# A change to a kernel

A Trainium2 kernel in raw Bass. Each change is traced through the code before it is run; then its result is given, and at the end why.

## The inputs

From the reference program:

~~~python
kernel_name = 'mk_vit_tower_d1_tok_img256_r4_a581df'
~~~

The reference program's inputs, by name, type and shape:

~~~text
x: float32 [16, 3, 224, 224]
L0_tok_W_embed: float32 [192, 64]
L0_tok_b_embed: float32 [64]
L0_tok_W_gcn: float32 [3, 64, 64]
L0_tok_b_gcn: float32 [3, 64]
L0_tok_W_out: float32 [64, 64]
L0_tok_b_out: float32 [64]
L0_tok_edge_index: int32 [2, 3024]
L0_attn_Win: float32 [64, 64]
L0_attn_bin_: float32 [64]
L0_attn_Wout: float32 [64, 64]
L0_attn_bout: float32 [64]
L0_attn_A: float32 [4, 64, 64]
L0_attn_Bm: float32 [4, 64, 64]
L0_attn_Cm: float32 [4, 64, 64]
L0_attn_Dm: float32 [4, 64, 64]
L0_ffn_attention_mask: float32 [8, 1, 1, 1024]
L0_ffn_wr: float32 [64, 1]
L0_ffn_br: float32 [1]
L0_ffn_w1: float32 [64, 256]
L0_ffn_b1: float32 [256]
L0_ffn_w2: float32 [256, 64]
L0_ffn_b2: float32 [64]
~~~

## The kernel

This version passes the check below. Parts that the changes do not touch are left out, as marked.

~~~python
from contextlib import ExitStack
import concourse.bass as bass
from concourse import mybir
F32 = mybir.dt.float32
BF16 = mybir.dt.bfloat16
I32 = mybir.dt.int32
ALU = mybir.AluOpType
ACT = mybir.ActivationFunctionType
AX = mybir.AxisListType
NB = 16
NP = NB // 2
HP = NP // 2
GRID = 28
N = GRID * GRID
TT = 112
NT = N // TT
HN = N // 2
CH = 64
LC = 28
NCH = N // LC
NG = 3
NL = 4
NE = 4 * GRID * (GRID - 1)
EC = 28
EP = NE // EC
ZW = 3 * LC + 4
QB = CH + 1
LEVELS = 5
KK = N // 2 - 1
UNITS = 2 * NT
EPS = 1e-5
RADIX = [29, 26, 23, 20, 17, 14, 11, 8, 5, 2, 0]
BW = TT + 2 * GRID
YB0 = 4
HALVES = 2 * NP
GH = GRID // 2
CHECK = 2
LATE = NP - 2
FIRST = 3
STEPS = 2 * NL
ORDER = {(4, 1): (5, 0), (5, 0): (4, 1)}
DVE_N = 5
def tower(nc, x, w_embed, b_embed, w_gcn, b_gcn, w_tok, b_tok, edges, w_in, b_in, w_out, b_out,
          A, B, C, D, wr, br, w1, b1, w2, b2,
          c_ident, c_tri, c_sum, c_pos, c_digit, c_edges, c_band, c_deg, out):
    ctx = ExitStack()
    with ctx:
        def sb(name, shape, dt=F32):
            return ctx.enter_context(nc.sbuf_tensor(name, shape, dt))
        def sem(name):
            return ctx.enter_context(nc.semaphore(name))
        PS = ctx.enter_context(nc.psum_tensor("PS", [128, 8, 512], F32))
        TOK = NT * NB * CH
        UC = sb("UC", [128, NP, N])
        UCF = UC[:, :, :].rearrange("p g n -> p (g n)")
        BIG = sb("BIG", [128, 2 * TOK])
        T = BIG[0:TT, 0:TOK].rearrange("p (k b c) -> p k b c", k=NT, b=NB)
        RES = BIG[0:TT, TOK:].rearrange("p (k b c) -> p k b c", k=NT, b=NB)
        HW = BIG[0:TT, 0:TOK].rearrange("p (k g m) -> p k g m", k=NT, g=NP)
        XP = BIG[0:84, 0:7168].rearrange("p (s g q) -> p s g q", s=4, g=GH)
        IOTA = BIG[:, 0:N]
        EF = BIG[0:EP, N:N + 2 * EC].rearrange("p (s j) -> p s j", s=2)
        CM = sb("CM", [128, NT * N])
        ADJ = CM[0:TT, :].rearrange("p (k n) -> p k n", k=NT)
        RW = CM[:, 0:LC * 128].rearrange("p (q n) -> p q n", q=LC)
        QC = (LC + 1) * QB
        Q = [BIG[0:CH, TOK + QC * l:TOK + QC * l + QC].rearrange("p (q c) -> p q c", c=QB) for l in range(NL - 1)]
        Q.append(CM[0:CH, 3328:3328 + QC].rearrange("p (q c) -> p q c", c=QB))
        r0 = TOK + 3 * QC
        PNN = BIG[0:CH, r0:r0 + 512].rearrange("p (l c) -> p l c", l=NL)
        tri_f = BIG[0:TT, r0 + 1024:r0 + 1024 + TT]
        EI = BIG[0:EP, r0 + 1136:r0 + 1192].bitcast(I32)
        EC_GRID = BIG[0:EP, r0 + 1192:r0 + 1248].bitcast(I32)
        PAR = CM[0:CH, 0:2048].rearrange("p (m l c) -> p m l c", m=4, l=NL)
        WIO = CM[0:CH, 2048:2304].rearrange("p (m c) -> p m c", m=2)
        PP = CM[0:CH, 2304:3328].rearrange("p (t k l c) -> p t k l c", t=2, k=2, l=NL)
        WOT = CM[0:CH, 3328 + QC:3328 + QC + 64]
        XS = sb("XS", [128, 2 * 2 * 1792])
        XIN = XS[0:84, :].rearrange("p (s w) -> p s w", s=2)
        AGG = XS[:, 0:2 * N].rearrange("p (s n) -> p s n", s=2)
        RZ = XS[:, 0:LC * ZW].rearrange("p (q z) -> p q z", q=LC)
        HID = XS[:, 0:8 * N].rearrange("p (s c n) -> p s c n", s=2, c=4)
        few = XS[0:TT, 8 * N:8 * N + TT].rearrange("p (k b) -> p k b", k=NT)
        XTB = sb("XTB", [128, 2 * 3 * HN])
        XT = XTB[:, :].rearrange("p (s c g i) -> p s c g i", s=2, c=3, g=GH)
        ONE = XTB[:, :].bitcast(BF16)
        EYEW = ONE[0:TT, 0:2 * N]
        OSRC = ONE[0:EP, 2 * N:4 * N].rearrange("p (s n) -> p s n", s=2)
        ODST = ONE[0:EP, 4 * N:4 * N + 2 * HN].rearrange("p (s n) -> p s n", s=2)
        DIAG = XTB[0:TT, 0:N].rearrange("p (k t) -> p k t", k=NT)
        GEL = XTB[0:TT, 0:1024].rearrange("p (s c) -> p s c", s=2)
        R = sb("R", [128, NL, LC, QB])
        RF = R[:, :, :, :].rearrange("p l q c -> p (l q c)")
        W1 = RF[:, 0:512].rearrange("p (q m) -> p q m", q=4)
        W2 = RF[:, 512:1024].rearrange("p (q m) -> p q m", q=4)
        WR = RF[:, 1024:2048].rearrange("p (g d b) -> p g d b", g=NP, d=8)
        SWS = sb("SWS", [128, NL, LEVELS, 128])
        SWD = sb("SWD", [128, NL, 2, CH])
        SWO = sb("SWO", [128, NL, 64])
        POS = sb("POS", [128, N])
        ST = POS[0:TT, 0:672].rearrange("p (h u s) -> p h u s", h=2, s=6)
        IDENT = sb("IDENT", [128, 128])
        II = sb("II", [64, 128])
        CEN = sb("CEN", [64, 128])
        TRI = sb("TRI", [TT, 2 * TT], BF16)
        SUMM = sb("SUMM", [128, 129])
        DIG = sb("DIG", [128, len(RADIX)], I32)
        ONES = sb("ONES", [128, 129])
        BAND = sb("BAND", [TT, BW])
        WE = sb("WE", [128, 3, 128])
        WG = sb("WG", [128, NG, 128])
        WL = sb("WL", [128, 3, 128])
        BIAS = sb("BIAS", [128, 10])
        BROW = sb("BROW", [TT, 5, CH])
        DG = sb("DG", [TT, 4, NT])
        DROW = sb("DROW", [128, N])
        NE_ = sb("NE_", [EP, 2])
        FLAG = sb("FLAG", [1, 1], I32)
        LNS = sb("LNS", [TT, 6, 56])
        MEAN = sb("MEAN", [TT, 2, 56])
        RSTD = sb("RSTD", [TT, 2, 56])
        SC = sb("SC", [128, 2, HP, LC + 1])
        SX = sb("SX", [128, HP, LC])
        ZS = sb("ZS", [64, 2, HP * LC])
        ZT = sb("ZT", [TT, 2, NT, 8])
        EJ = sb("EJ", [64, 4, TT])
        WROW = CM[:, 0:N]
        JUNK = CM[:, N:2 * N]
        GTR = CM[0:NB, 2 * N:3 * N]
        EQR = CM[0:NB, 3 * N:4 * N]
        KEY = sb("KEY", [128, 4], I32)
        CNT = sb("CNT", [128, 2])
        PREF = sb("PREF", [128, 2], I32)
        WTOK = sb("WTOK", [TT, NT, NB])
        GEB = sb("GEB", [TT, 2, NT, NB], BF16)
        GSUM = sb("GSUM", [TT, NB])
        GSB = sb("GSB", [TT, NB], BF16)
        WM = sb("WM", [TT, NT, NB])
        first_in = sem("first_in")
        emb_in = sem("emb_in")
        graph_in = sem("graph_in")
        par_in = sem("par_in")
        wts_in = sem("wts_in")
        late_in = sem("late_in")
        mlp_in = sem("mlp_in")
        wr_set = sem("wr_set")
        zeroed = sem("zeroed")
        x_in = [sem("x_in0"), sem("x_in1")]
        perm_a = sem("perm_a")
        perm_p = sem("perm_p")
        flag_mm = sem("flag_mm")
        flag_set = sem("flag_set")
        pre_mm = sem("pre_mm")
        pre_ev = sem("pre_ev")
        eye_set = sem("eye_set")
        hot = sem("hot")
# ... lines 157 to 159 left out
        dg_set = sem("dg_set")
# ... lines 161 to 166 left out
        emb_t = sem("emb_t")
        emb_tv = sem("emb_tv")
# ... lines 169 to 211 left out
        def bank():
            return PS[:, 4 + len(prep) % 4, :]
        def product(mms, copies, after):
            prep.append((mms, copies, after))
            return len(prep) - 1
        def level():
            level_end.append(len(prep))
            return len(prep) - 1
        def layers(ap):
            return ap.rearrange("p (l c) -> p l c", l=NL)
        def blocks(dst, src):
            return [(dst(slice(64 * a, 64 * a + 64), a), src(slice(64 * a, 64 * a + 64))) for a in range(2)]
        def build_prep():
# ... lines 225 to 240 left out
            while m < LC + 1:
# ... lines 242 to 256 left out
                if w <= 7:
                    level()
                last = len(prep) - 1
                turn = 1 - turn
                m *= 2
# ... lines 262 to 282 left out
                    c = bank()
                    o = c[:, 0:7 * QB].rearrange("p (q c) -> p q c", q=7)
                    product([(o, PAR[:, 1, l, :], Q[l][:, q:q + 7, :])], [(R[:, l, q:q + 7, :], o)], powers)
                last = level()
        build_prep()
        NPREP = len(prep)
        def prep_level(i):
            lo = level_end[i - 1] if 0 < i <= len(level_end) else 0
            if i >= len(level_end):
                return range(0)
            return range(lo, level_end[i])
        x_v = x.rearrange("b c (g i) w -> b (c g) (i w)", i=8)
        out_v = out.rearrange("b (k p) c -> p k b c", p=TT)
        halves = [slice(0, 64), slice(64, 128)]
        emb_loads = [(WE[s, :, s], w_embed.rearrange("(c q) m -> q c m", c=3)) for s in halves]
        emb_loads += [(BIAS[s, 0:1], b_embed.unsqueeze(1)) for s in halves] + [(POS[:, :], c_pos)]
        graph_loads = [
            (EI, edges.rearrange("s (p j) -> p s j", p=EP)), (EC_GRID, c_edges.rearrange("s (p j) -> p s j", p=EP)),
            (DG[:, 0, :], c_deg), (BAND[:, :], c_band),
        ]
        par_loads = [(PAR[:, m, :, 64 * a:64 * a + 64], w.rearrange("l n c -> n l c"))
                     for m, w, n in ((0, A, 1), (1, B, 2), (2, C, 1), (3, D, 2)) for a in range(n)]
        par_loads += [(WIO[:, j, 64 * a:64 * a + 64], w) for j, w in enumerate((w_in, w_out)) for a in range(2)]
        wts_loads = []
        for s in halves:
            wts_loads += [
                (WG[s, :, s], w_gcn.rearrange("l c m -> c l m")), (BIAS[s, 1:4], b_gcn.rearrange("l c -> c l")),
                (WL[s, 0, s], w_tok), (BIAS[s, 4:8], b1.rearrange("(q c) -> c q", c=64)), (BIAS[s, 9:10], wr),
            ]
        late_loads = [
            (tri_f, c_tri), (SUMM[:, :], c_sum), (DIG[:, :], c_digit),
            (BROW[:, 0, :], b_tok.partition_broadcast(TT)), (BROW[:, 1, :], b_in.partition_broadcast(TT)),
            (BROW[:, 2, :], b_out.partition_broadcast(TT)), (BROW[:, 3, :], b2.partition_broadcast(TT)),
            (BROW[:, 4, :], b2.partition_broadcast(TT)),
            (BIAS[:, 8:9], br.partition_broadcast(128)),
        ]
        def turned(r, h):
            if r < 2:
                return (2 * h + r) * NT
            q, h = ORDER.get((r - 1, h), (r - 1, h))
            return (q + 1) * UNITS + h * NT
        def normed(eng, q, h, k):
            q, h = ORDER.get((q, h), (q, h))
            if k < DVE_N:
                eng.wait_ge(t_ready, (2 * q + h) * DVE_N + k + 1)
            else:
                eng.wait_ge(t_ready_p, (2 * q + h) * (NT - DVE_N) + k - DVE_N + 1)
        ACT_E, POOL_E = [0, 1, 2], [3]
        def permuted(eng, e):
            n = e // 4
            if e % 4 in ACT_E:
                eng.wait_ge(perm_a, len(ACT_E) * n + ACT_E.index(e % 4) + 1)
            else:
                eng.wait_ge(perm_p, n + 1)
        def permute(eng, copy, e, done):
            g = e // 2
            eng.wait_ge(x_in[g % 2], 32 * (g // 2 + 1))
            if e >= 4:
                eng.wait_ge(emb_t, 3 * (e - 3))
            src = XIN[:, g % 2, :].rearrange("p (a g j) -> p g a j", a=16, g=GRID)
            copy(XP[:, e % 4, :, :].rearrange("p g (a j) -> p g a j", a=16),
                 src[:, GH * (e % 2):GH * (e % 2) + GH]).then_inc(done, 1)
        @block.sync
        def _(sp):
            def load_pair(g):
                for a in range(2):
                    sp.dma_start(XIN[:, g % 2, a * 1792:a * 1792 + 1792], x_v[2 * g + a]).then_inc(x_in[g % 2], 16)
            sp.dma_start(IDENT[:, :], c_ident).then_inc(first_in, 16)
            load_pair(0)
            sp.wait_ge(zeroed, 1)
            for dst, src in emb_loads:
                sp.dma_start(dst, src, allow_slow_non_contiguous=True).then_inc(emb_in, 16)
            for dst, src in par_loads[0:6]:
                sp.dma_start(dst, src).then_inc(par_in, 16)
            load_pair(1)
            for dst, src in par_loads[6:]:
                sp.dma_start(dst, src).then_inc(par_in, 16)
            for dst, src in graph_loads:
                sp.dma_start(dst, src).then_inc(graph_in, 16)
            sp.wait_ge(zeroed, 2)
            for dst, src in wts_loads:
                sp.dma_start(dst, src, allow_slow_non_contiguous=True).then_inc(wts_in, 16)
            for g in range(2, NP):
                permuted(sp, 2 * g - 4)
                permuted(sp, 2 * g - 3)
                load_pair(g)
            for l in range(NL):
                if l > 0:
                    sp.wait_ge(sconv_mm, 2 * l)
                else:
                    sp.wait_ge(zeroed, 3)
                    sp.wait_ge(pre_ev, NPREP)
                for a, s in enumerate(halves):
                    sp.dma_start(RW[s, :, 64 * a:64 * a + 64], R[s, l, :, 0:CH]).then_inc(taps_in, 16)
            sp.wait_ge(zeroed, 4)
            for s in halves:
                sp.dma_start(W1[s, :, s], w1.rearrange("c (q m) -> c q m", m=64)).then_inc(mlp_in, 16)
                sp.dma_start(W2[s, :, s], w2.rearrange("(q c) m -> c q m", c=64)).then_inc(mlp_in, 16)
            for g in range(LATE):
                sp.wait_ge(o_done, g + 1)
                for a in range(2):
                    sp.dma_start(out_v[:, :, 2 * g + a, :], T[:, :, 2 * g + a, :]).then_inc(stored, 16)
            for g in range(LATE, NP):
                for s in range(2):
                    sp.wait_ge(o_done, LATE + 2 * (g - LATE) + s + 1)
                    for a in range(2):
                        k = slice(4 * s, 4 if s == 0 else NT)
                        sp.dma_start(out_v[:, k, 2 * g + a, :], T[:, k, 2 * g + a, :]).then_inc(stored, 16)
            sp.wait_ge(stored, 16 * (NB + 2 * (NP - LATE)))
        @block.tensor
        def _(pe):
            mm = nc.tensor.matmul
            SXF = SX[:, :, :].rearrange("p g c -> p (g c)")
            def degree_rows(after):
                pe.wait_ge(dg_set, after)
                for k in range(NT):
                    last = mm(PS[:, 6 + k // 4, TT * (k % 4):TT * (k % 4) + TT], ONES[0:TT, 0:128], DIAG[:, k, :],
                              start=True, stop=True)
                last.then_inc(row_mm, 1)
            def grid_check(done):
                pe.wait_ge(pre_ev, done)
                pe.wait_ge(flag_mm, 1)
                mm(PS[0:1, 5, 0:1], ONES[0:EP, 0:1], NE_[:, 0:1], start=True, stop=True).then_inc(flag_mm, 1)
                degree_rows(1)
                pe.wait_ge(row_ev, 1)
                pe.wait_ge(flag_set, 1)
            def patches(e):
                permuted(pe, e)
                if e == 0:
                    pe.wait_ge(first_in, 16)
                for q in range(3):
                    if e > 0:
                        if q == 1:
                            pe.wait_ge(emb_tw, e)
                        else:
                            pe.wait_ge(emb_tv, 2 * e - 1 + q // 2)
                    for t in range(5 if q < 2 else 4):
                        last = nc.tensor.transpose(PS[:, q, 84 * t:84 * t + 84], XP[:, e % 4, 5 * q + t, :], IDENT[0:84, 0:84])
                    last.then_inc(emb_t, 1)
            def embed(e):
                pe.wait_ge(emb_tv, 2 * e + 2)
                pe.wait_ge(emb_tw, e + 1)
                if e > 0:
                    pe.wait_ge(emb_ev, e)
                for c in range(3):
                    last = mm(PS[:, 3, 0:HN], WE[:, c, :], XT[:, e % 2, c, :, :], start=(c == 0), stop=(c == 2))
                last.then_inc(emb_mm, 1)
            def prepare(i):
                for n in prep_level(i):
                    mms, _, after = prep[n]
                    need = max(after, n - 4)
                    if need >= 0:
                        pe.wait_ge(pre_ev, need + 1)
                    for o, lhsT, rhs in mms:
                        last = mm(o, lhsT, rhs, start=True, stop=True)
                    last.then_inc(pre_mm, 1)
            patches(0)
            pe.wait_ge(emb_in, 16 * len(emb_loads))
            for e in range(HALVES):
                if e + 1 < HALVES:
                    patches(e + 1)
                embed(e)
                if e == 0:
                    pe.wait_ge(par_in, 16 * len(par_loads))
                    pe.wait_ge(zeroed, 2)
                prepare(e)
                if e == CHECK:
                    grid_check(level_end[e])
            for i in range(HALVES, len(level_end)):
                prepare(i)
            pe.wait_ge(emb_ev, HALVES)
            pe.wait_ge(pre_ev, NPREP)
            pe.wait_ge(wts_in, 16 * len(wts_loads))
            pe.wait_ge(graph_in, 16 * len(graph_loads))
            other_graph = nc.tensor.value_load(FLAG[0:1, 0:1], min_val=0, max_val=2 * NE)
            with nc.tensor.If(other_graph > 0):
                pe.wait_ge(eye_set, 1)
                for s in range(2):
# ... lines 461 to 467 left out
                    with nc.tensor.Fori(0, EC // 2) as c:
                        for j in range(2):
                            pe.wait_ge(hot, c * 2 + (s * EC + j + 1))
                            for k in range(NT):
                                last = mm(PS[0:TT, k, 0:HN], OSRC[:, j, TT * k:TT * k + TT], ODST[:, j, :],
# ... lines 473 to 512 left out
            def token_major(n, h, k, w):
                for g in range(HP):
                    last = mm(PS[0:TT, n % 2, 128 * g:128 * g + 128], UC[:, HP * h + g, TT * k:TT * k + TT],
                              w, start=True, stop=True)
                last.then_inc(tok_mm, 1)
            def h1_units(h, k0, k1):
                for k in range(k0, k1):
                    n = h * UNITS + k
                    pe.wait_ge(h_ready, (NG - 1) * NP + HP * (h + 1))
                    if n >= 2:
                        pe.wait_ge(tok_ev, n - 1)
                    token_major(n, h, k, WL[:, 0, :])
            def last_aggregates(sparse):
                aggregate(NG - 1, sparse, 0, HP)
                for i in range(HP):
                    h1_units(0, 2 * i, min(2 * i + 2, NT))
                    aggregate(NG - 1, sparse, HP + i, HP + i + 1)
# ... lines 530 to 557 left out
            def win_units(h):
                for k in range(NT):
                    n = h * UNITS + NT + k
                    pe.wait_ge(uc_ready, turned(0, h) + k + 1)
                    pe.wait_ge(tok_ev, n - 1)
                    token_major(n, h, k, WL[:, 1, :])
            def mixer_input(h):
                transposes(0, h)
                win_units(h)
                transposes(1, h)
# ... lines 568 to 580 left out
            def output_taps(s, p0, p1):
                l, h = s // 2, s % 2
                for p in range(p0, min(p1, LC)):
                    if p == 0:
                        pe.wait_ge(toep, l + 1)
                        if s > 1:
                            pe.wait_ge(zt_ev, s - 1)
                    last = mm(PS[0:64, 4 + h, 0:TT], RZ[:, p, 0:64], UCF[:, HP * N * h + LC - 1 - p:HP * N * (h + 1):LC],
                              start=(p == 0), stop=(p == LC - 1))
                    if p == LC - 1:
                        last.then_inc(zconv_mm, 1)
            def scan(s, r):
                sh = 1 << (r - 1)
                pe.wait_ge(scan_ev, (LEVELS + 1) * s + r)
                o = PS[:, 6 + r % 2, 0:TT].rearrange("p (g c) -> p g c", g=HP)
                mm(o, IDENT[:, :], SC[:, (r - 1) % 2, :, 1:LC + 1], start=True, stop=True)
                mm(o[:, :, sh:LC], SWS[:, s // 2, r - 1, :], SC[:, (r - 1) % 2, :, 1:LC + 1 - sh],
                   start=False, stop=True, skip_group_check=True).then_inc(scan_mm, 1)
            def z_states(s):
                pe.wait_ge(scan_ev, (LEVELS + 1) * (s + 1))
                mm(PS[0:64, 4 + s % 2, 0:TT], SWO[:, s // 2, :], SXF, start=False, stop=True,
                   skip_group_check=True).then_inc(z_mm, 1)
            def z_tokens(s):
                pe.wait_ge(z_ev, s + 1)
                zv = ZS[:, :, :].rearrange("p a (g k c) -> p c k g a", g=HP, c=4)
                for c in range(4):
                    last = mm(PS[0:TT, 4 + s % 2, 128:128 + 8 * NT], EJ[:, c, :], zv[:, c], start=(c == 0), stop=(c == 3))
                last.then_inc(zt_mm, 1)
            def advance(s):
                for r in range(1, LEVELS + 1):
                    output_taps(s, 6 * r - 6, 6 * r)
                    scan(s, r)
                z_states(s)
                z_tokens(s)
            def direct(s, k):
                l, h = s // 2, s % 2
                n = 2 * UNITS + s * NT + k
                pe.wait_ge(tok_ev, n - 1)
                token_major(n, h, k, SWD[:, l, :, :])
            def project(h, k):
                w = h * NT + k
                pe.wait_ge(uc_ready, turned(5, h) + k + 1)
                if w >= 2:
                    pe.wait_ge(w_ev, w - 1)
                if h == 1:
                    pe.wait_ge(uc_ready, turned(5, h) + NT)
                for g in range(HP):
                    last = mm(PS[0:TT, 6 + w % 2, 128 * g:128 * g + 128], UC[:, HP * h + g, TT * k:TT * k + TT],
                              WL[:, 2, :], start=True, stop=True)
                last.then_inc(w_mm, 1)
# ... lines 631 to 649 left out
            def radix(r):
                pe.wait_ge(cnt_rd, r + 1)
                mm(PS[:, 7, 0:1], SUMM[:, 0:128], CNT[:, 1:2], start=True, stop=True).then_inc(rad_mm, 1)
            def masks():
                pe.wait_ge(msk_rd, 1)
# ... lines 655 to 666 left out
                mm(o, TRI[:, TT:2 * TT], GSB[:, :].unsqueeze(1).broadcast_to([TT, NT, NB]), start=False, stop=True,
                   skip_group_check=True).then_inc(msk_mm, 1)
            def up(g, q):
                for s in range(2):
                    n = 8 * g + 2 * q + s
                    if n >= 4:
                        pe.wait_ge(f_ev, n - 3)
                    else:
                        pe.wait_ge(tok_ev, 6 * UNITS)
                    mm(PS[:, n % 4, 0:HN], W1[:, q, :], UC[:, g, HN * s:HN * s + HN],
                       start=True, stop=True).then_inc(f_mm, 1)
            def down(g, s):
                n = 2 * g + s
                pe.wait_ge(f_ev, 8 * g + 8)
                if n >= 2:
                    pe.wait_ge(y_ev, n if g == LATE else n - 1)
                for k in range(4 * s, min(4 * s + 4, NT)):
                    for q in range(4):
                        last = mm(PS[0:TT, YB0 + s, 128 * (k - 4 * s):128 * (k - 4 * s) + 128],
                                  HID[:, g % 2, q, TT * k:TT * k + TT], W2[:, q, :], start=(q == 0), stop=(q == 3))
                last.then_inc(y_mm, 1)
            def pair(g, part):
                if part < 2:
                    up(g, 2 * part)
                    up(g, 2 * part + 1)
                else:
                    down(g, part - 2)
# ... lines 694 to 707 left out
                for g in range(NP):
                    last = mm(PS[:, 6 + s, 0:HN], WR[:, g, :, :].rearrange("p d b -> p (d b)"), UC[:, g, HN * s:HN * s + HN],
                              start=(g == 0), stop=(g == NP - 1))
            last.then_inc(r_mm, 1)
            r = 0
            for g in range(FIRST, NP):
                for part in range(4):
                    pair(g, part)
                    if r < len(RADIX):
                        radix(r)
                    elif r == len(RADIX):
                        masks()
                    r += 1
        @block.scalar
        def _(act):
            for e in range(-2, HALVES):
                if e + 2 < HALVES and (e + 2) % 4 in ACT_E:
                    permute(act, nc.scalar.copy, e + 2, perm_a)
                if e < 0:
                    continue
                if e >= 2:
                    act.wait_ge(emb_mm, e - 1)
                for q in (0, 2):
                    act.wait_ge(emb_t, 3 * e + q + 1)
                    n = 5 if q < 2 else 4
                    nc.scalar.copy(XT[:, e % 2, :, 5 * q:5 * q + n, :],
                                   PS[:, q, 0:84 * n].rearrange("p (g c i) -> p c g i", g=n, c=3)).then_inc(emb_tv, 1)
            act.wait_ge(wts_in, 16 * len(wts_loads))
            for l in range(NG):
                for g in range(NP):
                    n = l * NP + g
                    act.wait_ge(agg_sc, n + 1)
                    nc.scalar.activation(UC[:, g, :], AGG[:, n % 2, :], ACT.Relu,
                                         bias=BIAS[:, 1 + l:2 + l]).then_inc(h_ready, 1)
            def to_uc(r, h, k0=0, k1=NT):
                for k in range(k0, k1):
                    n = turned(r, h) + k
                    act.wait_ge(tp_mm, n + 1)
                    nc.scalar.copy(UC[:, HP * h:HP * h + HP, TT * k:TT * k + TT],
                                   PS[:, (6 if r >= 5 and h == 1 else 2) + n % 2, 0:HP * TT].rearrange("p (g t) -> p g t", g=HP))\
                        .then_inc(uc_ready, 1)
            to_uc(0, 0)
            to_uc(1, 0)
            def scan(s, r):
                if r == 0:
                    act.wait_ge(sconv_mm, s + 1)
                else:
                    act.wait_ge(scan_mm, LEVELS * s + r)
                src = PS[:, 6 + r % 2, 0:TT].rearrange("p (g c) -> p g c", g=HP)
                if r < LEVELS:
                    nc.scalar.copy(SC[:, r % 2, :, 1:LC + 1], src).then_inc(scan_ev, 1)
                else:
                    nc.scalar.copy(SX[:, :, 1:LC], src[:, :, 0:LC - 1]).then_inc(scan_ev, 1)
            def z_out(s):
                act.wait_ge(z_mm, s + 1)
                for a in range(2):
                    rows = slice(32 * a, 32 * a + 32)
                    ins = nc.scalar.copy(ZS[rows, a, :], PS[rows, 4 + s % 2, 0:TT])
                ins.then_inc(z_ev, 1)
            def z_tokens(s):
                act.wait_ge(zt_mm, s + 1)
                if s > 1:
                    act.wait_ge(tok_ev, 2 * UNITS + (s - 1) * NT)
                nc.scalar.copy(ZT[:, s % 2, :, :].rearrange("p k b -> p (k b)"),
                               PS[0:TT, 4 + s % 2, 128:128 + 8 * NT]).then_inc(zt_ev, 1)
            def advance(s):
                for r in range(LEVELS + 1):
                    scan(s, r)
                z_out(s)
                z_tokens(s)
            def gelu(s, k):
                n = 2 * UNITS + s * NT + k
                u = s * NT + k
                act.wait_ge(tok_mm, n + 1)
                if u >= 2:
                    act.wait_ge(gel_used, u - 1)
                for b in range(8):
                    ins = nc.scalar.activation(GEL[:, n % 2, CH * b:CH * b + CH], PS[0:TT, n % 2, CH * b:CH * b + CH],
                                               ACT.Gelu, bias=ZT[:, s % 2, k, b:b + 1])
                ins.then_inc(tok_ev, 1)
            act.wait_ge(zeroed, 3)
            advance(0)
            to_uc(0, 1)
            to_uc(1, 1)
            for s in range(STEPS):
                act.wait_ge(zt_ev, s + 1)
                for k in range(NT):
                    gelu(s, k)
                    if s > 0 and k < 3:
                        to_uc((s - 1) // 2 + 2, (s - 1) % 2, (0, 2, 5)[k], (2, 5, NT)[k])
                if s + 1 < STEPS:
                    advance(s + 1)
            def mlp_gelu(g):
                if g >= 2:
                    act.wait_ge(y_mm, 2 * g - 2)
                for q in range(4):
                    for s in range(2):
                        n = 8 * g + 2 * q + s
                        act.wait_ge(f_mm, n + 1)
                        nc.scalar.activation(HID[:, g % 2, q, HN * s:HN * s + HN], PS[:, n % 4, 0:HN],
                                             ACT.Gelu_apprx_tanh, bias=BIAS[:, 4 + q:5 + q]).then_inc(f_ev, 1)
            def y_out(g, s):
                nk, k0 = (4 if s == 0 else 3), 4 * s
                act.wait_ge(y_mm, 2 * g + s + 1)
                if s == 0:
                    act.wait_ge(res_b, 3 + g // HP)
                nc.scalar.copy(T[:, k0:k0 + nk, 2 * g:2 * g + 2, :].rearrange("p k a c -> p k (a c)"),
                               PS[0:TT, YB0 + s, 0:128 * nk].rearrange("p (k m) -> p k m", k=nk)).then_inc(y_ev, 1)
            to_uc(6, 0)
# ... lines 817 to 822 left out
                    y_out(g, 1)
                if g == 0:
                    to_uc(5, 1)
        @block.gpsimd
        def _(pool):
            chain = [0]
            def link(ins):
                chain[0] += 1
                ins.then_inc(pool_ch, 1)
                pool.wait_ge(pool_ch, chain[0])
            g_ = nc.gpsimd
            g_.memset(WE[:, :, :], 0.0)
            g_.memset(BIAS[:, :], 0.0).then_inc(zeroed, 1)
            g_.memset(ONES[:, 0:128], 1.0)
            g_.memset(ONES[:, 128:129], 1.0 / CH)
            pool.wait_ge(first_in, 16)
            g_.tensor_copy(II[:, 0:64], IDENT[0:64, 0:64])
            g_.tensor_copy(II[:, 64:128], IDENT[0:64, 0:64])
            for a in range(2):
                g_.tensor_scalar(CEN[:, 64 * a:64 * a + 64], IDENT[0:64, 0:64], -1.0 / CH, None, ALU.add)
            for l in range(NL):
                g_.tensor_copy(Q[l][:, 0, 0:CH], IDENT[0:64, 0:64])
            g_.memset(WG[:, :, :], 0.0)
            g_.memset(WL[:, :, :], 0.0)
            g_.memset(SWD[:, :, :, :], 0.0)
            g_.memset(SWO[:, :, :], 0.0)
            link(g_.memset(SWS[:, :, :, :], 0.0))
            g_.memset(TRI[:, TT:2 * TT], 1.0).then_inc(zeroed, 1)
            pool.wait_ge(zeroed, 2)
            for dst, src in late_loads:
                pool.dma_start(dst, src).then_inc(late_in, 16)
            def mixer_tables():
                g_.memset(SX[:, :, :], 0.0)
                link(g_.memset(SC[:, :, :, :], 0.0))
                g_.memset(ZS[:, :, :], 0.0)
                link(g_.memset(EJ[:, :, :], 0.0))
                for a in range(2):
                    rows = slice(32 * a, 32 * a + LC)
                    link(g_.tensor_copy(EJ[rows, :, :].rearrange("p c (d j) -> p (c d) j", j=LC)[:, 0:16:5, :],
                                        IDENT[rows, rows].unsqueeze(1).broadcast_to([LC, 4, LC])))
            for e in range(HALVES):
                if e % 4 in POOL_E:
                    permute(pool, g_.tensor_copy, e, perm_p)
                if e == 3:
                    pool.wait_ge(perm_p, 1)
                    mixer_tables()
                    pool.wait_ge(late_in, 16 * len(late_loads))
                    link(g_.tensor_copy(TRI[:, 0:TT], tri_f))
            pool.wait_ge(flag_set, 1)
            other_graph = nc.gpsimd.value_load(FLAG[0:1, 0:1], min_val=0, max_val=2 * NE)
            pool.wait_ge(perm_p, HALVES // 4)
            pool.wait_ge(emb_mm, HALVES)
            with nc.gpsimd.If(other_graph > 0):
                g_.memset(EYEW[:, :], 0.0).then_inc(pool_gen, 1)
                pool.wait_ge(pool_gen, 1)
                g_.affine_select(out=EYEW[:, :], in_=EYEW[:, :], compare_op=ALU.not_equal, fill=1.0, base=N,
                                 pattern=[[-1, 2 * N]], channel_multiplier=1).then_inc(pool_gen, 1)
                pool.wait_ge(pool_gen, 2)
                g_.iota(IOTA[:, :], pattern=[[1, N]], base=0, channel_multiplier=0,
                        allow_small_or_imprecise_dtypes=True).then_inc(eye_set, 1)
                pool.wait_ge(eye_set, 1)
            pool.wait_ge(agg_mm, NG * NP)
            pool.wait_ge(h_ready, NG * NP)
            link(g_.memset(RZ[:, :, :], 0.0))
            g_.memset(RW[:, :, :], 0.0).then_inc(zeroed, 1)
            pool.wait_ge(zeroed, 3)
            def norm(q, h, src):
                place = ORDER.get((q, h), (q, h))
                pool.wait_ge(mean_set, 2 * place[0] + place[1] + 1)
                for k in range(DVE_N, NT):
                    t = T[:, k, 8 * h:8 * h + 8, :]
                    mean, rstd = (v[:, h, 8 * k:8 * k + 8].unsqueeze(2).broadcast_to([TT, 8, CH]) for v in (MEAN, RSTD))
                    link(g_.tensor_tensor(t, src[:, k, 8 * h:8 * h + 8, :], mean, ALU.subtract))
                    g_.tensor_tensor(t, t, rstd, ALU.mult).then_inc(t_ready_p, 1)
            for h in range(2):
                norm(0, h, RES)
                pool.wait_ge(t_ready, (h + 1) * DVE_N)
                rv = RES[:, :, 8 * h:8 * h + 8, :]
                for k in range(NT):
                    ins = g_.tensor_tensor(rv[:, k], rv[:, k], BROW[:, 2, :].unsqueeze(1).broadcast_to([TT, 8, CH]), ALU.add)
                ins.then_inc(res_b, 1)
            def mlp_room():
                pool.wait_ge(taps_in, 32 * NL)
                pool.wait_ge(toep, NL)
                link(g_.memset(RF[:, 0:1024], 0.0))
                g_.memset(RF[:, 1024:2048], 0.0).then_inc(zeroed, 1)
                pool.wait_ge(zeroed, 4)
                for a, s in enumerate(halves):
                    flat = RF[s, 1024:2048]
# ... lines 912 to 914 left out
                g_.memset(GSUM[:, :], 0.0).then_inc(wr_set, 1)
                pool.wait_ge(wr_set, 1)
            def last_norm(h):
                norm(5, h, RES)
                for k in (DVE_N - 1, NT - 1):
                    normed(pool, 5, h, k)
                for k in range(NT):
                    rv = RES[:, k, 8 * h:8 * h + 8, :]
                    ins = g_.tensor_tensor(rv, rv, T[:, k, 8 * h:8 * h + 8, :], ALU.add)
                ins.then_inc(res_b, 1)
            def b2_added(g):
                pool.wait_ge(y_ev, 2 * g + 2)
                t = T[:, :, 2 * g:2 * g + 2, :].rearrange("p k a c -> p k (a c)")
                row = BROW[:, 3:5, :].rearrange("p a c -> p (a c)").unsqueeze(1).broadcast_to([TT, NT, 2 * CH])
                g_.tensor_tensor(t, t, row, ALU.add).then_inc(y_b, 1)
            for s in range(STEPS):
# ... lines 931 to 933 left out
                for k in range(NT):
                    u = s * NT + k
                    pool.wait_ge(tok_ev, 2 * UNITS + u + 1)
                    tv = T[:, k, 8 * h:8 * h + 8, :]
                    g_.tensor_tensor(tv, tv, GEL[:, u % 2, :].rearrange("p (b c) -> p b c", b=8),
# ... lines 939 to 947 left out
        def _(dve):
            chain = [0]
            v_ = nc.vector
            def link(ins):
                chain[0] += 1
                ins.then_inc(dve_ch, 1)
                dve.wait_ge(dve_ch, chain[0])
            def rsqrt(v, y, t, link=link):
                link(v_.tensor_scalar(t.bitcast(I32), v.bitcast(I32), 1, None, ALU.logical_shift_right))
                link(v_.tensor_scalar(y.bitcast(I32), t.bitcast(I32), -1.0, float(0x5f3759df), ALU.mult, ALU.add))
                for _ in range(3):
                    link(v_.scalar_tensor_tensor(out=t, in0=y, scalar=-0.5, in1=y, op0=ALU.mult, op1=ALU.mult))
                    link(v_.tensor_tensor(t, t, v, ALU.mult))
                    link(v_.scalar_tensor_tensor(out=y, in0=t, scalar=1.5, in1=y, op0=ALU.add, op1=ALU.mult))
            def degree_diagonal(link):
                rsqrt(DG[:, 0, :], DG[:, 1, :], DG[:, 2, :], link)
                for k in range(NT):
                    ins = v_.tensor_scalar(DIAG[:, k, :], IDENT[0:TT, 0:TT], DG[:, 1, k:k + 1], None, ALU.mult)
                ins.then_inc(dg_set, 1)
            def degree_rows(n):
                dve.wait_ge(row_mm, n)
                v_.tensor_copy(DROW[:, 0:4 * TT], PS[:, 6, 0:4 * TT])
                v_.tensor_copy(DROW[:, 4 * TT:N], PS[:, 7, 0:3 * TT]).then_inc(row_ev, 1)
            def grid_edges():
                dve.wait_ge(graph_in, 16 * len(graph_loads))
                link(v_.tensor_tensor(EC_GRID.bitcast(F32), EI, EC_GRID, ALU.not_equal))
                v_.tensor_reduce(NE_[:, 0:1], EC_GRID.bitcast(F32), AX.X, ALU.add).then_inc(flag_mm, 1)
                degree_diagonal(link)
            def grid_check():
                dve.wait_ge(flag_mm, 2)
                v_.tensor_copy(FLAG[:, :], PS[0:1, 5, 0:1]).then_inc(flag_set, 1)
                degree_rows(1)
            dve.wait_ge(first_in, 16)
            def group(e):
                if e >= 2:
                    dve.wait_ge(emb_mm, e - 1)
                dve.wait_ge(emb_t, 3 * e + 2)
                v_.tensor_copy(XT[:, e % 2, :, 5:10, :],
                               PS[:, 1, 0:420].rearrange("p (g c i) -> p c g i", g=5, c=3)).then_inc(emb_tw, 1)
            def embedded(e):
                dve.wait_ge(emb_mm, e + 1)
                cols = slice(GH * (e % 2), GH * (e % 2) + GH)
                v_.scalar_tensor_tensor(out=UC[:, e // 2, :].rearrange("p (i g) -> p g i", i=GRID)[:, cols, :],
                                        in0=PS[:, 3, 0:HN].rearrange("p (g i) -> p g i", g=GH), scalar=BIAS[:, 0:1],
                                        in1=POS[:, :].rearrange("p (i g) -> p g i", i=GRID)[:, cols, :],
                                        op0=ALU.add, op1=ALU.add).then_inc(emb_ev, 1)
            def prepare(i):
                for n in prep_level(i):
                    dve.wait_ge(pre_mm, n + 1)
                    for dst, src in prep[n][1]:
                        ins = v_.tensor_copy(dst, src)
                    ins.then_inc(pre_ev, 1)
            group(0)
            dve.wait_ge(emb_in, 16 * len(emb_loads))
            for e in range(HALVES):
                if e + 1 < HALVES:
                    group(e + 1)
                embedded(e)
                if e == CHECK:
                    grid_edges()
                prepare(e)
                if e == CHECK:
                    grid_check()
            for i in range(HALVES, len(level_end)):
                prepare(i)
            dve.wait_ge(pre_ev, NPREP)
            other_graph = nc.vector.value_load(FLAG[0:1, 0:1], min_val=0, max_val=2 * NE)
            with nc.vector.If(other_graph > 0):
                general = [0]
                def glink(ins):
                    general[0] += 1
                    ins.then_inc(dve_gen, 1)
                    dve.wait_ge(dve_gen, general[0])
                dve.wait_ge(eye_set, 1)
                glink(v_.tensor_copy(EF, EI.rearrange("p (s j) -> p s j", s=2)))
                for s in range(2):
                    with nc.vector.Fori(0, EC // 2) as c:
                        for j in range(2):
                            dve.wait_ge(hot_mm, c * 2 + (s * EC + j + 1))
                            v_.tensor_scalar(OSRC[:, j, :], IOTA[0:EP, :], EF[:, 0, bass.ds(c * 2 + j, 1)], None, ALU.is_equal)
                            v_.tensor_scalar(ODST[:, j, :], IOTA[0:EP, HN * s:HN * s + HN], EF[:, 1, bass.ds(c * 2 + j, 1)],
                                             None, ALU.is_equal).then_inc(hot, 1)
                    dve.wait_ge(hot_mm, (s + 1) * EC + 2)
                    for k in range(NT):
                        v_.tensor_copy(ADJ[:, k, HN * s:HN * s + HN], PS[0:TT, k, 0:HN]).then_inc(adj_ev, 1)
                dve.wait_ge(deg_mm, 1)
                glink(v_.tensor_copy(DG[:, 0, :], PS[0:TT, 0, 0:NT]))
                degree_diagonal(glink)
                degree_rows(2)
            def scale(l, g):
                n = l * NP + g
                dve.wait_ge(agg_mm, n + 1)
                if n >= 2:
                    dve.wait_ge(h_ready, n - 1)
                b0 = 4 + 2 * (n % 2)
                v_.tensor_tensor(AGG[:, n % 2, :].rearrange("p (s j) -> p s j", s=2), PS[:, b0:b0 + 2, 0:HN],
                                 DROW[:, :].rearrange("p (s j) -> p s j", s=2), ALU.mult).then_inc(agg_sc, 1)
            for l in range(NG):
                for h in range(2):
                    for k in range(NT):
# ... lines 1048 to 1051 left out
                        v_.tensor_scalar(HW[:, k, HP * h:HP * h + HP, :].rearrange("p g m -> p (g m)"), PS[0:TT, n % 2, :],
                                         DG[:, 1, k:k + 1], None, ALU.mult).then_inc(hw_ev, 1)
                for g in range(NP if l + 1 < NG else HP):
                    scale(l, g)
            def statistics(q, h, src, k):
                if k == 0 and q > 0:
                    normed(dve, q - 1, h, NT - 1)
                for b in range(8):
                    ins = v_.bn_stats(ST[:, h, 8 * k + b, :], src[:, k, 8 * h + b, :])
                if k + 1 == NT:
                    link(ins)
            def norm(q, h, src, ready=None, twice=False):
                if ready:
                    for k in range(NT):
# ... lines 1066 to 1088 left out
                for k in range(DVE_N + 1):
                    if k < DVE_N:
                        chain[0] += 1
                        v_.tensor_tensor(t[:, k], src[:, k, 8 * h:8 * h + 8, :], mean[:, k], ALU.subtract).then_inc(dve_ch, 1)
                    if k > 0:
                        dve.wait_ge(dve_ch, chain[0] - (k < DVE_N))
                        v_.tensor_tensor(t[:, k - 1], t[:, k - 1], rstd[:, k - 1], ALU.mult).then_inc(t_ready, 1)
            def row(j):
                return BROW[:, j, :].unsqueeze(1).broadcast_to([TT, 8, CH])
            def from_psum(n, h, k, dst, other):
                dve.wait_ge(tok_mm, n + 1)
                v_.tensor_tensor(dst[:, k, 8 * h:8 * h + 8, :], PS[0:TT, n % 2, :].rearrange("p (b c) -> p b c", b=8),
                                 other, ALU.add).then_inc(tok_ev, 1)
            def h1_unit(h, k):
                n = h * UNITS + k
                from_psum(n, h, k, RES, row(0))
                dve.wait_ge(tok_ev, n + 1)
                statistics(0, h, RES, k)
            def toeplitz(l):
                for a, s in enumerate(halves):
                    flat = RZ[s, :, :].rearrange("p q z -> p (q z)")
                    diag = bass.AP(tensor=flat.tensor, offset=flat.offset + LC + 32 * a,
                                   ap=[list(flat.ap[0]), [ZW - 1, LC], [1, LC]])
                    link(v_.tensor_copy(diag, R[s, l, :, CH].unsqueeze(1).broadcast_to([64, LC, LC])))
                v_.memset(RZ[halves[1], :, 60:64], 0.0)
                v_.memset(RZ[halves[0], :, LC:60], 0.0).then_inc(toep, 1)
            dve.wait_ge(late_in, 16 * len(late_loads))
            for i in range(HP):
                for k in range(2 * i, min(2 * i + 2, NT)):
# ... lines 1118 to 1129 left out
            def last_norm(h):
                dve.wait_ge(res_b, h + 1)
                for k in range(NT):
                    w = h * NT + k
                    dve.wait_ge(w_mm, w + 1)
                    rv = RES[:, k, 8 * h:8 * h + 8, :]
                    v_.tensor_tensor(rv, PS[0:TT, 6 + w % 2, :].rearrange("p (b c) -> p b c", b=8), rv, ALU.add).then_inc(w_ev, 1)
                    dve.wait_ge(w_ev, w + 1)
                    statistics(5, h, RES, k)
                norm(5, h, RES)
# ... lines 1140 to 1147 left out
            def threshold(key):
                link(v_.tensor_scalar(KEY[:, 1:2], key, 31, -1, ALU.arith_shift_right, ALU.bitwise_xor))
                link(v_.tensor_scalar(KEY[:, 2:3], KEY[:, 1:2], -2147483648, None, ALU.bitwise_or))
                link(v_.tensor_tensor(KEY[:, 3:4], KEY[:, 2:3], key, ALU.bitwise_xor))
            def radix(r):
                sh = RADIX[r]
                tail = r == len(RADIX) - 1
                link(v_.tensor_tensor(KEY[:, 0:1], PREF[:, 0:1], DIG[:, r:r + 1], ALU.bitwise_or))
                threshold(KEY[:, 0:1])
                link(v_.tensor_scalar(JUNK, WROW, KEY[:, 3:4].bitcast(F32), 0.0, ALU.is_ge, ALU.add, accum_out=CNT[:, 0:1]))
                v_.tensor_scalar(CNT[:, 1:2], CNT[:, 0:1], SUMM[:, 128:129], 0.5 if tail else 1.0, ALU.is_ge,
                                 ALU.mult).then_inc(cnt_rd, 1)
            def digit(r):
                dve.wait_ge(rad_mm, r + 1)
                link(v_.tensor_scalar(PREF[:, 1:2], PS[:, 7, 0:1], -1.0, None, ALU.add))
                if RADIX[r]:
                    link(v_.tensor_scalar(PREF[:, 1:2], PREF[:, 1:2], RADIX[r], None, ALU.logical_shift_left))
                link(v_.tensor_tensor(PREF[:, 0:1], PREF[:, 0:1], PREF[:, 1:2], ALU.bitwise_or))
            def mask_rows():
                threshold(PREF[:, 0:1])
                thr = KEY[0:NB, 3:4].bitcast(F32)
                v_.tensor_scalar(GTR, WROW[0:NB, :], thr, None, ALU.is_gt)
                v_.tensor_scalar(EQR, WROW[0:NB, :], thr, None, ALU.is_equal).then_inc(msk_rd, 1)
# ... lines 1171 to 1182 left out
            def finish(g, k0=0, k1=NT):
                t = T[:, k0:k1, 2 * g:2 * g + 2, :]
                w = WM[:, k0:k1, 2 * g:2 * g + 2].unsqueeze(3).broadcast_to([TT, k1 - k0, 2, CH])
                link(v_.tensor_tensor(t, t, w, ALU.mult))
                v_.tensor_tensor(t, t, RES[:, k0:k1, 2 * g:2 * g + 2, :], ALU.add).then_inc(o_done, 1)
            def y_out(g, s):
                k0, k1 = (0, 4) if s == 0 else (4, NT)
                dve.wait_ge(y_mm, 2 * g + s + 1)
                dve.wait_ge(res_b, 4)
                row = BROW[:, 3:5, :].rearrange("p a c -> p (a c)").unsqueeze(1).broadcast_to([TT, k1 - k0, 2 * CH])
                v_.tensor_tensor(T[:, k0:k1, 2 * g:2 * g + 2, :].rearrange("p k a c -> p k (a c)"),
                                 PS[0:TT, YB0 + s, 0:128 * (k1 - k0)].rearrange("p (k m) -> p k m", m=128),
                                 row, ALU.add).then_inc(y_ev, 1)
                dve.wait_ge(y_ev, 2 * g + s + 1)
# ... lines 1197 to 1211 left out
_INS = ["x", "L0_tok_W_embed", "L0_tok_b_embed", "L0_tok_W_gcn", "L0_tok_b_gcn", "L0_tok_W_out", "L0_tok_b_out",
# ... lines 1213 to 1252 left out
def kernel(**inputs):
# ... lines 1254 to 1259 left out
    for name, value in given:
        a = np.ascontiguousarray(value)
        arrays[f"in_{name}"] = a
        args.append(nc.dram_tensor(f"in_{name}", a.shape, mybir.dt.from_np(a.dtype), kind="ExternalInput").ap())
    out = nc.dram_tensor("out_0", (NB, N, CH), F32, kind="ExternalOutput").ap()
# ... lines 1265 to 1268 left out
~~~

## The check

Each version is built for the chip and then run in the instruction-level simulator with its race detector on. The run must end, and the outputs must be finite and agree with the reference within bounds. A version can fail by a data race, a semaphore race, a deadlock, NaN or inf, wrong values, a read of memory that it has not written, or a refusal by the build. The simulator fills memory that was never written with NaN and refuses most reads of bytes that still belong to an earlier tile.

## Change 1, to the kernel above

~~~diff
--- before.py
+++ after.py
@@ -34,7 +34,7 @@
 YB0 = 4
 HALVES = 2 * NP
 GH = GRID // 2
-CHECK = 2
+CHECK = 3
 LATE = NP - 2
 FIRST = 3
 STEPS = 2 * NL
@@ -68,9 +68,11 @@
         Q.append(CM[0:CH, 3328:3328 + QC].rearrange("p (q c) -> p q c", c=QB))
         r0 = TOK + 3 * QC
         PNN = BIG[0:CH, r0:r0 + 512].rearrange("p (l c) -> p l c", l=NL)
-        tri_f = BIG[0:TT, r0 + 1024:r0 + 1024 + TT]
-        EI = BIG[0:EP, r0 + 1136:r0 + 1192].bitcast(I32)
-        EC_GRID = BIG[0:EP, r0 + 1192:r0 + 1248].bitcast(I32)
+        DIAG = BIG[0:TT, r0 + 512:r0 + 512 + N].rearrange("p (k t) -> p k t", k=NT)
+        tri_f = BIG[0:TT, r0 + 512 + N:r0 + 512 + N + TT]
+        e0 = 3328 + QC + 64
+        EI = CM[0:EP, e0:e0 + 2 * EC].bitcast(I32)
+        EC_GRID = CM[0:EP, e0 + 2 * EC:e0 + 4 * EC].bitcast(I32)
         PAR = CM[0:CH, 0:2048].rearrange("p (m l c) -> p m l c", m=4, l=NL)
         WIO = CM[0:CH, 2048:2304].rearrange("p (m c) -> p m c", m=2)
         PP = CM[0:CH, 2304:3328].rearrange("p (t k l c) -> p t k l c", t=2, k=2, l=NL)
@@ -87,7 +89,6 @@
         EYEW = ONE[0:TT, 0:2 * N]
         OSRC = ONE[0:EP, 2 * N:4 * N].rearrange("p (s n) -> p s n", s=2)
         ODST = ONE[0:EP, 4 * N:4 * N + 2 * HN].rearrange("p (s n) -> p s n", s=2)
-        DIAG = XTB[0:TT, 0:N].rearrange("p (k t) -> p k t", k=NT)
         GEL = XTB[0:TT, 0:1024].rearrange("p (s c) -> p s c", s=2)
         R = sb("R", [128, NL, LC, QB])
         RF = R[:, :, :, :].rearrange("p l q c -> p (l q c)")
@@ -138,6 +139,7 @@
         WM = sb("WM", [TT, NT, NB])
         first_in = sem("first_in")
         emb_in = sem("emb_in")
+        pos_in = sem("pos_in")
         graph_in = sem("graph_in")
         par_in = sem("par_in")
         wts_in = sem("wts_in")
@@ -295,10 +297,10 @@
         out_v = out.rearrange("b (k p) c -> p k b c", p=TT)
         halves = [slice(0, 64), slice(64, 128)]
         emb_loads = [(WE[s, :, s], w_embed.rearrange("(c q) m -> q c m", c=3)) for s in halves]
-        emb_loads += [(BIAS[s, 0:1], b_embed.unsqueeze(1)) for s in halves] + [(POS[:, :], c_pos)]
+        pos_loads = [(BIAS[s, 0:1], b_embed.unsqueeze(1)) for s in halves] + [(POS[:, :], c_pos)]
         graph_loads = [
             (EI, edges.rearrange("s (p j) -> p s j", p=EP)), (EC_GRID, c_edges.rearrange("s (p j) -> p s j", p=EP)),
-            (DG[:, 0, :], c_deg), (BAND[:, :], c_band),
+            (BAND[:, :], c_band),
         ]
         par_loads = [(PAR[:, m, :, 64 * a:64 * a + 64], w.rearrange("l n c -> n l c"))
                      for m, w, n in ((0, A, 1), (1, B, 2), (2, C, 1), (3, D, 2)) for a in range(n)]
@@ -348,15 +350,16 @@
                 for a in range(2):
                     sp.dma_start(XIN[:, g % 2, a * 1792:a * 1792 + 1792], x_v[2 * g + a]).then_inc(x_in[g % 2], 16)
             sp.dma_start(IDENT[:, :], c_ident).then_inc(first_in, 16)
+            sp.dma_start(DG[:, 0, :], c_deg).then_inc(first_in, 16)
             load_pair(0)
             sp.wait_ge(zeroed, 1)
             for dst, src in emb_loads:
                 sp.dma_start(dst, src, allow_slow_non_contiguous=True).then_inc(emb_in, 16)
-            for dst, src in par_loads[0:6]:
+            for dst, src in pos_loads:
+                sp.dma_start(dst, src, allow_slow_non_contiguous=True).then_inc(pos_in, 16)
+            for dst, src in par_loads:
                 sp.dma_start(dst, src).then_inc(par_in, 16)
             load_pair(1)
-            for dst, src in par_loads[6:]:
-                sp.dma_start(dst, src).then_inc(par_in, 16)
             for dst, src in graph_loads:
                 sp.dma_start(dst, src).then_inc(graph_in, 16)
             sp.wait_ge(zeroed, 2)
@@ -409,7 +412,7 @@
             def patches(e):
                 permuted(pe, e)
                 if e == 0:
-                    pe.wait_ge(first_in, 16)
+                    pe.wait_ge(first_in, 32)
                 for q in range(3):
                     if e > 0:
                         if q == 1:
@@ -720,11 +723,9 @@
                     r += 1
         @block.scalar
         def _(act):
-            for e in range(-2, HALVES):
-                if e + 2 < HALVES and (e + 2) % 4 in ACT_E:
-                    permute(act, nc.scalar.copy, e + 2, perm_a)
-                if e < 0:
-                    continue
+            for e in range(2):
+                permute(act, nc.scalar.copy, e, perm_a)
+            for e in range(HALVES):
                 if e >= 2:
                     act.wait_ge(emb_mm, e - 1)
                 for q in (0, 2):
@@ -732,6 +733,8 @@
                     n = 5 if q < 2 else 4
                     nc.scalar.copy(XT[:, e % 2, :, 5 * q:5 * q + n, :],
                                    PS[:, q, 0:84 * n].rearrange("p (g c i) -> p c g i", g=n, c=3)).then_inc(emb_tv, 1)
+                if e + 2 < HALVES and (e + 2) % 4 in ACT_E:
+                    permute(act, nc.scalar.copy, e + 2, perm_a)
             act.wait_ge(wts_in, 16 * len(wts_loads))
             for l in range(NG):
                 for g in range(NP):
@@ -835,7 +838,7 @@
             g_.memset(BIAS[:, :], 0.0).then_inc(zeroed, 1)
             g_.memset(ONES[:, 0:128], 1.0)
             g_.memset(ONES[:, 128:129], 1.0 / CH)
-            pool.wait_ge(first_in, 16)
+            pool.wait_ge(first_in, 32)
             g_.tensor_copy(II[:, 0:64], IDENT[0:64, 0:64])
             g_.tensor_copy(II[:, 64:128], IDENT[0:64, 0:64])
             for a in range(2):
@@ -972,12 +975,12 @@
                 dve.wait_ge(graph_in, 16 * len(graph_loads))
                 link(v_.tensor_tensor(EC_GRID.bitcast(F32), EI, EC_GRID, ALU.not_equal))
                 v_.tensor_reduce(NE_[:, 0:1], EC_GRID.bitcast(F32), AX.X, ALU.add).then_inc(flag_mm, 1)
-                degree_diagonal(link)
             def grid_check():
                 dve.wait_ge(flag_mm, 2)
                 v_.tensor_copy(FLAG[:, :], PS[0:1, 5, 0:1]).then_inc(flag_set, 1)
                 degree_rows(1)
-            dve.wait_ge(first_in, 16)
+            dve.wait_ge(first_in, 32)
+            degree_diagonal(link)
             def group(e):
                 if e >= 2:
                     dve.wait_ge(emb_mm, e - 1)
@@ -998,12 +1001,12 @@
                         ins = v_.tensor_copy(dst, src)
                     ins.then_inc(pre_ev, 1)
             group(0)
-            dve.wait_ge(emb_in, 16 * len(emb_loads))
+            dve.wait_ge(pos_in, 16 * len(pos_loads))
             for e in range(HALVES):
                 if e + 1 < HALVES:
                     group(e + 1)
                 embedded(e)
-                if e == CHECK:
+                if e == CHECK - 1:
                     grid_edges()
                 prepare(e)
                 if e == CHECK:
~~~

### Trace

1. The hunks in order.
- `CHECK` 2 to 3: places of the grid check on PE and DVE.
- `DIAG` moves from `XTB` to `BIG`; `tri_f` shifts in `BIG`; `EI` and `EC_GRID` move to `CM`.
- New semaphore `pos_in`; `emb_loads` keeps two weight loads, `pos_loads` takes two bias loads and `POS`.
- The `c_deg` load moves from `graph_in` to `first_in`.
- Sync: all `par_loads` precede `load_pair(1)`.
- PE, Pool and DVE wait `first_in` 32.
- Scalar: permute `e + 2` follows the `XT` copies of `e`.
- - DVE: `degree_diagonal(link)` runs at the start, `grid_edges` at `CHECK - 1`, and the wait after `group(0)` is on `pos_in`.

2. Space. `TOK` = 7·16·64 = 7168, `QC` = 29·65 = 1885, `r0` = 7168 + 5655 = 12823. `PNN` takes columns 12823 to 13335, `DIAG` 13335 to 14119, `tri_f` 14119 to 14231; `BIG` ends at 14336. In `CM`, `Q[3]` ends at 5213, `WOT` at 5277, `EI` at 5333, `EC_GRID` at 5389; the end is 7·784 = 5488. All fit without touching neighbours, and fp32 columns keep the 4-byte alignment. `EP` = 3024/28 = 108 rows, within 128.

3. Which other views cover the new bytes? `RES` covers `DIAG` and `tri_f`. `DIAG` is read by PE in `degree_rows(1)`, which ends in `row_mm`; DVE, the printed writer of `RES` through `from_psum`, waits `row_mm` 1 long before `h1_unit`. `tri_f` lies at offset 6951 of `RES`: k = 6, samples 12 to 14, so half 1. Pool reads it in `link(g_.tensor_copy(TRI[:, 0:TT], tri_f))` at e = 3 and waits its completion. Pool then permutes e = 7, giving `perm_p` 2, on which PE waits before `patches(7)`; `h1_unit(1, ...)` is far behind that. Ordered.

4. `ADJ` and `EI`. `ADJ` covers all of `CM`; its k = 6, s = 1 part is columns 5096 to 5488, right over `EI`. Its printed writes sit in the other-graph branch, after `glink(v_.tensor_copy(EF, EI...))`, whose completion DVE waits for. `NE_` was reduced earlier still. `RW` is zeroed only in columns 0 to 3584, and `WROW`, `JUNK`, `GTR`, `EQR` come at the end. The first writer of `EI` and `EC_GRID` is their DMA, and DVE waits `graph_in` at 16·3 = 48 before reading. `aggregate` is left out, so its reads are not judged.

5. `first_in` now carries two DMAs. The Trainium skill's DMA page warns that increments of two transfers in flight can fill one count together. A wait at 16 would therefore be unsafe, but the printed waits in PE's `patches(0)`, Pool and DVE are all 32, the whole total. Both `IDENT` and `DG[:, 0, :]` have landed then.

6. Does `degree_diagonal` have its inputs at the start? `rsqrt` reads `DG[:, 0, :]`, writes `DG` 1 and 2, and every step passes through `link`, which increments and waits `dve_ch`. The chain numbers follow issue order, so moving the call shifts both sides alike. The seven `DIAG` writes read `IDENT` and `DG[:, 1, k]`, both settled; the last increments `dg_set` to 1. PE reads only after `pe.wait_ge(dg_set, after)` with 1. VectorE is strict FIFO on the skill's page, so the last increment follows the six earlier writes. Nobody else has written those columns.

7. `emb_in` and `pos_in`. PE waits 16·2 = 32 and then reads `WE`, which those two loads fill after `zeroed` 1. DVE waits `pos_in` 48 and reads `BIAS[:, 0:1]` and `POS` in `embedded`. Does Scalar depend on the old count? Its biases are columns 1 to 7, covered by `wts_in`, so no printed reader loses a guard. `BIAS` was zeroed before `zeroed` 1, which Sync awaits before `pos_loads`.

8. Scalar order, a possible cycle. First trips: permutes 0 and 1 wait `x_in[0]` 32. Then e = 0 waits `emb_t` 1 and 3, from `patches(0)`, which needs only permute 0. Then permute 2 waits `x_in[1]` 32; `load_pair(1)` has no wait beyond `zeroed` 1. PE runs `patches(1)`, `embed(0)` (which needs `emb_tv` 2, from e = 0), then `patches(2)`, needing permute 2.
Middle, e = 4: copies wait `emb_mm` 3 and `emb_t` 13 and 15; `patches(4)` is issued before `embed(3)`. Permute 6 then waits `emb_t` 9, already passed, and `x_in[1]` 64, from `load_pair(3)`, which needs permutes 2 and 3. Permute 3 is Pool's, on `x_in[1]` 32.
Last: e = 13 would make permute 15, which is Pool's; e = 12 makes 14; e = 14 and 15 permute nothing. `patches(e+1)` always needs a permute issued after copies of e − 1, and those need only `patches(e-1)` and `embed(e-3)` or older work. No cycle. `perm_a` still counts 0, 1, 2, 4, 5, 6 in order.

9. The check at e = 3. DVE at e = 2 runs `grid_edges`, giving `flag_mm` 1, then `prepare(2)`, `group(4)` at e = 3, `embedded(3)`, `prepare(3)`, then waits `flag_mm` 2. PE at e = 3 issues `patches(4)`, `embed(3)`, `prepare(3)`, then waits `pre_ev` at `level_end[3]` and `flag_mm` 1. `group(4)` needs `emb_t` 14 and `emb_mm` 3, both ahead of that on PE. The graph loads were issued by Sync before `zeroed` 2, so the e = 2 wait cannot close a loop.
PSUM: bank 5 takes the flag, banks 6 and 7 the degree rows, after all prep copies through level 3 have read their banks. PE then waits `row_ev` 1 and `flag_set` 1 before the next prep product. `patches(4)` uses banks 0 to 2 only. No bank is shared in time.

10. Does `level_end[3]` exist? `build_prep` is partly left out. The visible m doubles 1, 2, 4, 8, 16 with `level()` for small w, and the tap section calls `level()` again in a loop; more than four entries is what the visible lines suggest, but the list is not fully shown.

11. Does DVE read `FLAG` safely in `value_load`? It waits `pre_ev` at `NPREP`, met by copies of later levels that complete after the `FLAG` write on the FIFO engine. Pool waits `flag_set` 1 itself and PE did so in `grid_check`. `DROW` is covered likewise.

12. Operands. The `DIAG` and `EC_GRID` operands all start at partition 0, so no two inputs start in different quadrants. The old `DIAG` shared `XT` slot 0; with e = 4 copies now possible before the check, that would have collided, and the move to `BIG` removes it.

13. Weighing. No fault was found on the printed lines. The riskiest new access is PE's read of `DIAG` in its new place inside `RES`, closed by `pe.wait_ge(dg_set, after)` before it and `dve.wait_ge(row_mm, n)` after it. The remaining doubt is the hidden part of `build_prep` and `aggregate`. The forecast is that the version passes.

Verdict before the run: it passes the check (chance of passing: 92 in 100).

### Result

The version passed the check.

## Why change 1 passed

A near version failed with a data race:

~~~text
RaceCondition: Single-core race (core 0)
READ(XTB) without proper synchronization with prior op WRITE(XTB) which is Activation instruction #15, but this READ is only synchronized with Activation instructions through #13.
Prior Instruction I-4072 : ACT TensorCopy wait:S[emb_t]>=13 out=[dt.float32@XTB_set:[[2352, 128], [392, 3], [1, 140]]] in=[dt.float32@PS_set:[[4096, 128], [28, 3], [84, 5], [1, 28]]]  update:S[emb_tv]++1
[cut]
~~~

From that version to this one (the hunks that bear on the fault; 7 others are left out):

~~~diff
--- before.py
+++ after.py
@@ -69,7 +69,9 @@
         r0 = TOK + 3 * QC
         PNN = BIG[0:CH, r0:r0 + 512].rearrange("p (l c) -> p l c", l=NL)
-        tri_f = BIG[0:TT, r0 + 1024:r0 + 1024 + TT]
-        EI = BIG[0:EP, r0 + 1136:r0 + 1192].bitcast(I32)
-        EC_GRID = BIG[0:EP, r0 + 1192:r0 + 1248].bitcast(I32)
+        DIAG = BIG[0:TT, r0 + 512:r0 + 512 + N].rearrange("p (k t) -> p k t", k=NT)
+        tri_f = BIG[0:TT, r0 + 512 + N:r0 + 512 + N + TT]
+        e0 = 3328 + QC + 64
+        EI = CM[0:EP, e0:e0 + 2 * EC].bitcast(I32)
+        EC_GRID = CM[0:EP, e0 + 2 * EC:e0 + 4 * EC].bitcast(I32)
         PAR = CM[0:CH, 0:2048].rearrange("p (m l c) -> p m l c", m=4, l=NL)
         WIO = CM[0:CH, 2048:2304].rearrange("p (m c) -> p m c", m=2)
@@ -88,5 +90,4 @@
         OSRC = ONE[0:EP, 2 * N:4 * N].rearrange("p (s n) -> p s n", s=2)
         ODST = ONE[0:EP, 4 * N:4 * N + 2 * HN].rearrange("p (s n) -> p s n", s=2)
-        DIAG = XTB[0:TT, 0:N].rearrange("p (k t) -> p k t", k=NT)
         GEL = XTB[0:TT, 0:1024].rearrange("p (s c) -> p s c", s=2)
         R = sb("R", [128, NL, LC, QB])
~~~

The easiest place to break is the PE read of `DIAG`. With `CHECK = 3`, PE issues `patches(4)` and `embed(3)` before `degree_rows(1)`, so `emb_t` can reach 13 before the read. `XT` slot 0 is columns 0 to 1176 of `XTB`; the old `DIAG` took columns 0 to 784. Scalar's e = 4 copy waits only `emb_mm` 3 and `emb_t` 13, so it could overwrite `DIAG`.

The near version kept `DIAG = XTB[0:TT, 0:N]`. Its message names I-4072, waiting `S[emb_t]>=13`, as ACT #15. Counted from 1 in the starting kernel's Scalar order, which fits the message, #15 is the e = 4, q = 0 copy and #13 is the last copy of e = 3, for which `embed(3)` waits. The reader is cut off; likely it is PE's `DIAG` matmul. The rule, from the message: the read must be synchronized with the prior write.

The line that keeps this version right is `DIAG = BIG[0:TT, r0 + 512:r0 + 512 + N]`, columns 13335 to 14119, inside `RES`. DVE's later `RES` writes follow its `row_mm` wait. In the starting kernel, `CHECK = 2` put `degree_rows(1)` ahead of `patches(4)` on PE, so `emb_t` 13 came after the read.

On a chip. No chip run of this version is shown, and a pass in the simulator leaves that open.

The trace in hindsight. The forecast was right. Step 12 reached the decisive cause: "with e = 4 copies now possible before the check, that would have collided". Step 13 then named only the new place inside `RES` as the riskiest access.

Step 8 is false in "`patches(e+1)` always needs a permute issued after copies of e − 1": `patches` of 3, 7, 11 and 15 need Pool's permutes, and `patches(1)` needs one issued before any copies. The absence of a cycle still stands.

Step 10 guessed: "The visible m doubles 1, 2, 4, 8, 16"; only `m *= 2` and the loop test are printed, not the starting value. It rested on left-out `build_prep` lines. Step 4 left the `aggregate` reads open; the pass shows no fault there on the run path.

To carry over. When a step that uses a buffer aliased onto a rotating slot moves one loop trip later, check which producer of that slot's next use is now issued ahead of it, and whether its waits still cover the aliased read.
